# Patch embedding, two attention layers and a branched MLP, by image pairs

A Trainium2 kernel in raw Bass, and a series of changes to it. Each change is traced through the code, then its result is given.

The kernel takes 64 images as 32 pairs and runs four phases; in the two joint ("ab") loops, layer "a" works on pair `it + 1` while layer "b" and the MLP finish pair `it`. Each `Phase` holds one list of steps, and every engine walks that list: SP and Activation issue DMAs, PE does the matmuls and transposes into the PSUM tensors `bank` and `score_ps`, and Vector, Activation and Pool do the rest. Order between engines in these steps comes from semaphores whose wait values `Phase` computes from `signals`, with `upto` counting through a step and `ahead` counting what stands before it. `h2` carries layer "a"'s output to the next trip, and `x2` collects the output that `out` stores. `LEAD` starts the counts of `out_done` and `f_ready` at 1, and two Vector memsets of `carrier` raise the real semaphores to match.

## The inputs

The reference program's inputs, by name, type and shape:

~~~text
x: float32 [64, 3, 224, 224]
L0_tok_W: float32 [192, 768]
L0_tok_b: float32 [192]
L0_tok_class_token: float32 [1, 192]
L0_tok_pos_embed: float32 [197, 192]
L0_attn_w_qkv: float32 [192, 576]
L0_attn_w_proj: float32 [192, 192]
L0_attn_b_proj: float32 [192]
L0_ffn_gumbel_weights: float32 [3]
L0_ffn_n1l_g: float32 [192]
L0_ffn_n1l_b: float32 [192]
L0_ffn_n1s_g: float32 [192]
L0_ffn_n1s_b: float32 [192]
L0_ffn_w_qkv: float32 [192, 576]
L0_ffn_w_proj: float32 [192, 192]
L0_ffn_b_proj: float32 [192]
L0_ffn_n2l_g: float32 [192]
L0_ffn_n2l_b: float32 [192]
L0_ffn_n2s_g: float32 [192]
L0_ffn_n2s_b: float32 [192]
L0_ffn_w_fc1: float32 [192, 768]
L0_ffn_b_fc1: float32 [768]
L0_ffn_w_fc2: float32 [768, 192]
L0_ffn_b_fc2: float32 [192]
~~~

## The kernel

This version passes the check below. Parts that the changes do not touch are left out, as marked.

~~~python
import concourse.bass as bass
from concourse import mybir
from contextlib import ExitStack
import numpy as np
B, NTOK, D = 64, 197, 192
HEADS, HD = 12, 16
HID = 4 * D
NP, PS, CH, IMG = 14, 16, 3, 224
T = 99
TI = 2 * T
TP = 2 * TI
PAIRS = B // 2
LARGE = PAIRS // 2
HC = HID // 128
NPASS = 5
KEEP_CH = [D, D // 2, D // 3]
KEEP_HEADS = [HEADS, HEADS // 2, HEADS // 3]
IMW = 2 * PS + IMG * NP
EPS = 1e-5
HT_SLOTS = 9
def attention(x):
    steps = []
    for k in range(12):
        steps.append((x, "score", k))
        if k >= 2 and k % 2 == 0:
            steps.append((x, "pv", k // 2 - 1))
            if (k // 2 - 1) % 2 == 1:
                steps.append((x, "ot", (k // 2 - 1) // 2))
    return steps + [(x, "pv", 5), (x, "ot", 2)]
def split(x, n):
    return [(x, "split", n)] + [(x, "xT", 3 * n + c) for c in range(3)]
def project_in(x):
    return [(x, "qk", 0), (x, "qk", 1), (x, "qk", 2), (x, "stack", 0), (x, "v", 0), (x, "v", 1)]
def back(x):
    return [(x, "back", t) for t in range(4)]
def merge(a, b):
    out, j = [], 0
    for i, s in enumerate(a):
        out.append(s)
        while j < len(b) and (j + 1) * len(a) <= (i + 1) * len(b):
            out.append(b[j])
            j += 1
    return out + b[j:]
def mlp(branches):
    steps = []
    for n in range(branches):
        steps += [("b", "fc1", n * HC + m) for m in range(HC)]
        steps += [("b", "fc2", 2 * n), ("b", "fc2", 2 * n + 1)]
    return steps
A_HEAD = [("a", "img", 0), ("a", "tok", 0), ("a", "img", 1)]
A_IN = [("a", "tok", 1), ("a", "norm", 0)]
A_OUT = [("a", "proj", 0), ("a", "proj", 1)]
B_IN = [("b", "norm", 0)] + split("b", 0) + project_in("b")
B_MAX = [("b", "max", k) for k in range(12)] + [("b", "mrow", 0)]
B_OUT = [("b", "proj", 0), ("b", "proj", 1), ("b", "norm", 1)]
def order(kind, branches):
    att_a, att_b = attention("a"), attention("b")
    tail = split("b", 2) + mlp(branches) + [("b", "out", 0)]
    if kind == "a":
        return A_HEAD + A_IN + split("a", 0) + project_in("a") + att_a + back("a") + split("a", 1) + A_OUT
    if kind == "b":
        return B_IN + B_MAX + att_b + back("b") + split("b", 1) + B_OUT + tail
    cut = [att_b.index(("b", "ot", g)) + 1 for g in (0, 1)]
    return (A_HEAD + B_IN + A_IN + split("a", 0) + project_in("a") + B_MAX + att_a
            + att_b[:cut[0]] + back("a") + att_b[cut[0]:cut[1]] + split("a", 1) + att_b[cut[1]:]
            + back("b") + split("b", 1) + B_OUT + A_OUT + tail)
PHASES = [("a", 0, 1, -1), ("ab", 1, LARGE, 0), ("ab", 3, PAIRS - LARGE - 1, LARGE), ("b", 3, 1, PAIRS - 1)]
BANK_STEPS = ("tok", "xT", "qk", "v", "pv", "back", "proj", "mrow", "fc1", "fc2")
SCORE_STEPS = ("score", "max")
def signals(step, turn):
    x, what, n = step
    if what == "tok":
        return {"tok_made": 1, f"bank_read{turn}": 1}
    if what in ("xT", "v", "back", "proj", "mrow", "fc1", "fc2"):
        s = {f"bank_full{turn}": 1, f"bank_read{turn}": 1}
        if what == "back":
            s["rden_ready"] = 1
        if what == "mrow":
# ... lines 79 to 90 left out
    if what == "norm":
# ... lines 92 to 94 left out
        if (x, n) == ("b", 0):
            s.update(y_ready=1, yb_ready=1)
        if (x, n) == ("b", 1):
            s.update(f_half=1, f_ready=1)
        return s
    if what == "split":
        return {"hi_ready": 1, "split_done": 3}
    if what == "stack":
        return {f"stack_in_{x}": 24 * 16}
    if what == "out":
        return {"out_done": 4 * 16}
    raise KeyError(what)
LEAD = {"out_done": 1, "f_ready": 1}
class Phase:
    def __init__(self, spec, start):
        self.kind, self.branches, self.count, self.first = spec
        self.steps = order(self.kind, self.branches)
        self.start = dict(start)
        self.turn, self.before, self.after = {}, {}, {}
        banks = scores = probs = 0
        so_far = {}
        for step in self.steps:
            x, what, n = step
            if what == "ot":
                self.turn[step] = self.turn[(x, "pv", 2 * n)]
            elif what == "pv" and n % 2 == 1:
                self.turn[step] = self.turn[(x, "pv", n - 1)]
            elif what in BANK_STEPS:
                self.turn[step] = banks % 4
                banks += 1
            elif what in SCORE_STEPS:
                self.turn[step] = scores % 2
                scores += 1
            self.before[step] = dict(so_far)
            for name, k in signals(step, self.turn.get(step)).items():
                so_far[name] = so_far.get(name, 0) + k
            self.after[step] = dict(so_far)
        self.per = so_far
        self.end = {k: self.start.get(k, 0) + self.count * so_far.get(k, 0) for k in {**start, **so_far}}
    def value(self, name, inside, it):
        base = self.start.get(name, 0) + inside
        per = self.per.get(name, 0)
        if self.count == 1 or per == 0:
            return base
        return (it - self.first) * per + base
    def upto(self, name, step, it, k=None):
        inside = self.after[step].get(name, 0) if k is None else self.before[step].get(name, 0) + k
        return self.value(name, inside, it)
    def ahead(self, name, step, it):
        v = self.value(name, self.before[step].get(name, 0), it)
        return None if isinstance(v, int) and v == 0 else v
def make_phases():
    phases, start = [], dict(LEAD)
    for spec in PHASES:
        phases.append(Phase(spec, start))
        start = phases[-1].end
    return phases
def passes(width):
    if width == D:
        return [(0, 0, 128, 0), (1, 0, 128, 1), (2, 0, 128, 2), (0, 0, 128, 3), (1, 64, 128, 4)]
    if width > 64:
        return [(0, 0, width, 0), (1, 0, 64, 1), (2, 0, width - 64, 2), (0, 0, width, 3)]
    return [(0, 0, width, 0), (1, 0, width, 1), (0, 0, width, 3)]
def build(nc, I, out):
    f32, f32r = mybir.dt.float32, mybir.dt.float32r
    ALU, ACT, AX = mybir.AluOpType, mybir.ActivationFunctionType, mybir.AxisListType
    phases = make_phases()
    with ExitStack() as ctx:
        def sb(name, shape, dt=f32):
            return ctx.enter_context(nc.sbuf_tensor(name, shape, dt))
# ... lines 165 to 194 left out
        vt = {x: sb(f"vt_{x}", [T, 4, HEADS, 32]) for x in "ab"}
        probs = sb("probs", [T, 4, 2, TP])
        h = sb("h", [T, 4, D])
        h2 = sb("h2", [T, 4, D])
        y = sb("y", [T, 4, D])
        x2 = sb("x2", [T, 4, D])
        hid = sb("hid", [128, HT_SLOTS, TP])
        stats = {x: sb(f"stats_{x}", [T, 4, 6]) for x in "ab"}
        mv = {x: sb(f"mv_{x}", [T, 4, 2]) for x in "ab"}
        ve = {x: sb(f"ve_{x}", [T, 2, 4]) for x in "ab"}
        rstd = {x: sb(f"rstd_{x}", [T, 2, 4]) for x in "ab"}
        rden = {x: sb(f"rden_{x}", [T, 4, HEADS]) for x in "ab"}
        carrier = sb("carrier", [1, 1 + len(LEAD)])
        neg_max = sb("neg_max", [T, 4, HEADS])
        max_rows = sb("max_rows", [HEADS, TP], f32r)
        xs = {x: parts[x][0:T, :].rearrange("p (t n) -> p t n", t=4) for x in "ab"}
        qk_lo = {x: parts[x][:, 0:3 * TP].rearrange("p (c n) -> p c n", c=3) for x in "ab"}
        oT = qk_hi
        stage = hid[:, :, :].rearrange("p s n -> p (s n)")
        one_row = hid[0:1, HT_SLOTS - 1, :]
        score_ps = ctx.enter_context(nc.psum_tensor("score_ps", [128, 4, 512], f32))
        bank = ctx.enter_context(nc.psum_tensor("bank", [128, 4, 512], f32))
        names = sorted({n for p in phases for n in p.end})
        sem = {n: ctx.enter_context(nc.semaphore(n)) for n in names}
        vec_chain = ctx.enter_context(nc.semaphore("vec_chain"))
        setup_in = ctx.enter_context(nc.semaphore("setup_in"))
        setup_sums = ctx.enter_context(nc.semaphore("setup_sums"))
        setup_done = ctx.enter_context(nc.semaphore("setup_done"))
        setup_link = ctx.enter_context(nc.semaphore("setup_link"))
        def slots(n):
            return stage[:, 0:3 * n].rearrange("p (s n) -> p s n", s=3)
        def raw(n, s):
            return stage[:, s * n:(s + 1) * n]
        def raw_hi(n):
            return stage[64:128, n:2 * n]
        TASKS = {0: ["tok", "in_a", "out_a", "const_a"], 1: ["in_b", "out_b", "const_b", "fc1", "fc2"],
# ... lines 231 to 256 left out
        for k in range(4):
            for task in TASKS[k]:
                n_load += 16 * len(loads(k, task))
                n_task += 1
                at_load[k, task], at_task[k, task] = n_load, n_task
        def setup_sync(sp, k):
            for task in TASKS[k]:
                if at_task[k, task] > 1:
                    sp.wait_ge(setup_done, at_task[k, task] - 1)
                for dst, src in loads(k, task):
                    sp.dma_start(dst, src).then_inc(setup_in, 16)
        def setup_tensor(pe, k):
            mm = nc.tensor.matmul
            for task in TASKS[k]:
# ... lines 271 to 278 left out
                if task == "in_b":
# ... lines 280 to 282 left out
                    for c, n in ((0, 128), (1, 64)):
                        at = 2 * D + c * 128
                        mm(bank[128 - n:128, 2, c:c + 1], raw(576, 0)[:, at:at + n], shift[:, 0:1], start=True, stop=False)
                        last = mm(bank[128 - n:128, 2, c:c + 1], raw_hi(576)[:, at:at + n], shift[64:128, 1:2], start=False, stop=True)
                if task == "out_b" and k == 2:
                    pe.wait_ge(setup_link, link_at["cols"])
                    for s in range(3):
                        last = mm(bank[:, s, 0:D], hid[0:3, 3, s * 128:(s + 1) * 128], rows[0:3, 0:D], start=True, stop=True)
                if task in ("const_a", "const_b"):
                    last = mm(bank[0:T, 3, 0:D], ones[0:1, 0:T], bout_row[:, :], start=True, stop=task == "const_a")
                    if task == "const_b":
                        mm(bank[0:T, 3, 0:D], vbr(0), raw(D, 0), start=False, stop=False)
                        last = mm(bank[0:T, 3, 0:D], vbr(1), raw_hi(D), start=False, stop=True)
                if task == "fc1":
                    for n in range(phases[k].branches):
                        low = min(KEEP_CH[n], 128)
                        for m in range(HC):
                            at = bank[:, (0, 2, 3)[n], m:m + 1]
                            last = mm(at, stage[0:low, m * 128:(m + 1) * 128], shift[0:low, 0:1], start=True, stop=low < 128)
                            if low == 128:
                                last = mm(at, raw_hi(HID)[:, m * 128:(m + 1) * 128], shift[64:128, 1:2], start=False, stop=True)
                if task == "fc2":
                    last = mm(bank[0:T, 1, 0:D], ones[0:1, 0:T], b2_row[:, :], start=True, stop=True)
                    if k == 2:
                        last = mm(bank[:, 0, 0:3], ones[:, :], gum_row[:, :], start=True, stop=True)
                if last is not None:
                    last.then_inc(setup_sums, 1)
        def vbr(c):
            return stage[(0, 64)[c]:128, 3 * D + c * T:3 * D + (c + 1) * T]
        HAS_SUMS = {"tok", "in_b", "const_a", "const_b", "fc1", "fc2"}
# ... lines 313 to 318 left out
        def setup_vector(v, k, links):
            def link(ins):
                links[0] += 1
                ins.then_inc(setup_link, 1)
                v.wait_ge(setup_link, links[0])
            def store(w, n):
                link(nc.vector.tensor_copy(w[:, 0:3, :], slots(n)))
                nc.vector.tensor_tensor(w[:, 3, :], raw(n, 0), w[:, 0, :].bitcast(f32), ALU.subtract)
                return nc.vector.tensor_tensor(w[64:128, 4, :], raw_hi(n), w[64:128, 1, :].bitcast(f32), ALU.subtract)
            for task in TASKS[k]:
# ... lines 329 to 352 left out
                if task == "out_b":
                    if k == 2:
                        for s in range(3):
                            link(nc.vector.tensor_tensor(raw(D, s), bank[:, s, 0:D], raw(D, s), ALU.mult))
                        link(nc.vector.tensor_tensor(bout_row[:, :], bank[0:1, 0, 0:D], bout_row[:, :], ALU.mult))
                        link(nc.vector.tensor_tensor(b2_row[:, :], bank[0:1, 0, 0:D], b2_row[:, :], ALU.mult))
                    link(nc.vector.memset(stage[:, 3 * D:3 * D + 2 * T], 1.0))
                    for c in range(2):
                        link(nc.vector.tensor_scalar(vbr(c), vbr(c), v_bias[(0, 64)[c]:128, c:c + 1], None, ALU.mult))
                    last = store(w_out["b"], D)
                if task in ("const_a", "const_b"):
                    last = nc.vector.tensor_copy(const_out[task[-1]][:, :], bank[0:T, 3, 0:D])
                if task == "fc1":
                    for n in range(phases[k].branches):
                        nc.vector.tensor_tensor(bias_fc1[:, n, :], bank[:, (0, 2, 3)[n], 0:HC], fc1_raw[:, :], ALU.add)
                    for s in range(3):
                        link(nc.vector.tensor_scalar(raw(HID, s), raw(HID, s), gain[:, s:s + 1], None, ALU.mult))
                    last = store(w_fc1, HID)
                if task == "fc2":
                    src = stage[:, 0:HC * D].rearrange("p (m n) -> p m n", m=HC)
                    if k == 1:
                        nc.vector.tensor_copy(w_fc2[:, :, 0:D], src)
                    else:
                        link(nc.vector.tensor_copy(gum_all[:, :], bank[:, 0, 0:3]))
                        at = 0
                        for n in range(3):
                            nc.vector.tensor_scalar(w_fc2[:, :, at:at + KEEP_CH[n]], src[:, :, 0:KEEP_CH[n]],
                                                    gum_all[:, n:n + 1], None, ALU.mult)
                            at += KEEP_CH[n]
                    last = nc.vector.tensor_copy(const_fc2[:, :], bank[0:T, 1, 0:D])
                last.then_inc(setup_done, 1)
        def tok_rows(v):
            nc.vector.tensor_copy(w_fc2[0:2, 0, 0:D - T], rows[0:2, D + T:2 * D])
            return nc.vector.tensor_copy(w_fc2[0:2, 0, D - T:T], rden["a"][0:2, 0, 0:6])
# ... lines 387 to 408 left out
        def tile_mm(dst, lhs, rhs, first, last):
            return nc.tensor.matmul(dst, lhs, rhs, start=first, stop=last)
        def by_feature(dst, x, w, col, width, n0=0, n=TP):
            ps = passes(width)
            for j, (c, r0, r1, s) in enumerate(ps):
                ins = tile_mm(dst, w[r0:r1, s, col:col + 128], xT[x][r0:r1, c, n0:n0 + n], j == 0, j == len(ps) - 1)
            return ins
        def by_token(dst, x, tt, w, col, n):
            ps = passes(D)
            for j, (c, r0, r1, s) in enumerate(ps):
                ins = tile_mm(dst, xT[x][r0:r1, c, tt * T:(tt + 1) * T], w[r0:r1, s, col:col + n], j == 0, j == len(ps) - 1)
            return ins
        def unit(n):
            g, i, hp = n // 4, (n // 2) % 2, n % 2
            return g, i, hp, 2 * g + hp
        def sync_step(sp, ph, step, it):
            x, what, n = step
            if what == "img":
                b = n if ph.kind == "a" else sp.snap(2 * (it + 1) + n)
                made = ph.ahead("tok_made", step, it)
                if made is not None:
                    sp.wait_ge(sem["tok_made"], made)
                for g in range(2):
                    for c in range(CH):
                        p = (g * CH + c) * PS
                        at = PS - g * (PS // 2)
                        sp.dma_start(img[p:p + PS, at:at + NP * IMG].rearrange("p (py w) -> p py w", w=IMG),
                                     I["x"][b, c].rearrange("(py ph) w -> ph py w", ph=PS)).then_inc(sem["img_in"], 16)
            if what == "stack":
                last = (x, "qk", 2)
                sp.wait_ge(sem[f"bank_read{ph.turn[last]}"], ph.upto(f"bank_read{ph.turn[last]}", last, it))
                v = ph.ahead("pv_done", step, it)
                if v is not None:
                    sp.wait_ge(sem["pv_done"], v)
                for side, dst, kinds in ((0, q_st, "hhl"), (1, k_st, "hlh")):
                    for b2 in range(2):
# ... lines 445 to 451 left out
            if what == "mrow":
                t = ph.turn[step]
                sp.wait_ge(sem[f"bank_read{t}"], ph.upto(f"bank_read{t}", step, it))
                for e in range(2):
                    sp.dma_start(q_st["b"][64 * e + 48:64 * e + 49, :, :].bitcast(f32),
                                 max_rows[6 * e:6 * e + 6, :].bitcast(f32)).then_inc(sem["mrow_in"], 16)
        def tensor_step(pe, ph, step, it):
            x, what, n = step
            t = ph.turn.get(step)
            def bank_free():
                v = ph.ahead(f"bank_read{t}", step, it)
                if v is not None:
                    pe.wait_ge(sem[f"bank_read{t}"], v)
            if what == "tok":
                bank_free()
                pe.wait_ge(sem["img_in"], ph.upto("img_in", ("a", "img", n), it))
                for u in range(2):
                    for j in range(PS // 2):
                        at = u * (T - 1) * PS + u * PS + j
                        ins = tile_mm(bank[0:T, t, u * D:(u + 1) * D], img[:, at:at + (T - 1) * PS + 1:PS],
                                      w_tok[:, j, :], j == 0, j == PS // 2 - 1)
                ins.then_inc(sem["tok_made"], 1)
            if what == "xT":
                bank_free()
                s = (x, "split", n // 3)
                pe.wait_ge(sem["split_done"], ph.upto("split_done", s, it))
                c = n % 3
                for tt in range(4):
                    ins = nc.tensor.transpose(bank[:, t, tt * T:(tt + 1) * T], xs[x][:, tt, c * 128:(c + 1) * 128], ident[0:T, 0:T])
                ins.then_inc(sem[f"bank_full{t}"], 1)
            if what in ("qk", "v", "proj", "fc1"):
                bank_free()
                which = {"qk": 0, "v": 0, "proj": 1, "fc1": 2}[what]
                for c in range(3):
                    st = (x, "xT", 3 * which + c)
                    pe.wait_ge(sem[f"bank_read{ph.turn[st]}"], ph.upto(f"bank_read{ph.turn[st]}", st, it))
                if what == "qk":
                    ins = by_feature(bank[:, t, 0:TP], x, w_in[x], n * 128, D)
                if what == "fc1":
                    ins = by_feature(bank[:, t, 0:TP], x, w_fc1, n % HC * 128, KEEP_CH[n // HC])
                if what in ("v", "proj"):
                    w, col = (w_in[x], 2 * D) if what == "v" else (w_out[x], 0)
                    for u in range(2):
                        ins = by_token(bank[0:T, t, u * D:(u + 1) * D], x, 2 * n + u, w, col, D)
                ins.then_inc(sem[f"bank_full{t}"], 1)
            if what in SCORE_STEPS:
                v = ph.ahead(f"score_read{t}", step, it)
# ... lines 499 to 513 left out
            if what == "pv":
# ... lines 515 to 517 left out
                for hp in range(2):
                    st = (x, "score", 2 * n + hp)
                    pe.wait_ge(sem[f"score_read{ph.turn[st]}"], ph.upto(f"score_read{ph.turn[st]}", st, it))
                st = (x, "v", i)
                pe.wait_ge(sem[f"bank_read{ph.turn[st]}"], ph.upto(f"bank_read{ph.turn[st]}", st, it))
                for u in range(2):
                    keys = T - u
# ... lines 525 to 531 left out
            if what == "back":
                bank_free()
                st = (x, "ot", 2)
                pe.wait_ge(sem[f"bank_read{ph.turn[st]}"], ph.upto(f"bank_read{ph.turn[st]}", st, it))
                for g in range(3):
                    ins = nc.tensor.transpose(bank[0:T, t, g * 128:(g + 1) * 128], oT[x][:, g, n * T:(n + 1) * T], ident[:, :])
                ins.then_inc(sem[f"bank_full{t}"], 1)
            if what == "mrow":
                bank_free()
                for k in (10, 11):
                    st = ("b", "max", k)
                    pe.wait_ge(sem[f"score_read{ph.turn[st]}"], ph.upto(f"score_read{ph.turn[st]}", st, it))
                for tt in range(4):
                    ins = nc.tensor.transpose(bank[0:HEADS, t, tt * T:(tt + 1) * T], neg_max[:, tt, :], ident[0:T, 0:T])
                ins.then_inc(sem[f"bank_full{t}"], 1)
            if what == "fc2":
                bank_free()
                br, i = n // 2, n % 2
                st = ("b", "fc1", br * HC + HC - 1)
                for m in range(HC):
                    st = ("b", "fc1", br * HC + m)
                    pe.wait_ge(sem[f"bank_read{ph.turn[st]}"], ph.upto(f"bank_read{ph.turn[st]}", st, it))
                width, at = KEEP_CH[br], sum(KEEP_CH[:br])
                for u in range(2):
                    tt = 2 * i + u
                    for m in range(HC):
                        ins = tile_mm(bank[0:T, t, u * D:u * D + width], hid[:, (br * HC + m) % HT_SLOTS, tt * T:(tt + 1) * T],
                                      w_fc2[:, m, at:at + width], m == 0, m == HC - 1)
                ins.then_inc(sem[f"bank_full{t}"], 1)
        def full(eng, ph, step, it):
            t = ph.turn[step]
            eng.wait_ge(sem[f"bank_full{t}"], ph.upto(f"bank_full{t}", step, it))
            return t
        def scalar_step(act, ph, step, it):
# ... lines 566 to 596 left out
            if what == "fc1":
                t = full(act, ph, step, it)
                if n >= HT_SLOTS:
                    for i in range(2):
                        st = ("b", "fc2", 2 * ((n - HT_SLOTS) // HC) + i)
                        act.wait_ge(sem[f"bank_full{ph.turn[st]}"], ph.upto(f"bank_full{ph.turn[st]}", st, it))
                nc.scalar.activation(hid[:, n % HT_SLOTS, :], bank[:, t, 0:TP], ACT.Gelu,
                                     bias=bias_fc1[:, n // HC, n % HC:n % HC + 1]).then_inc(sem[f"bank_read{t}"], 1)
            if what == "out":
                for i in range(2):
                    st = ("b", "fc2", 2 * ph.branches - 2 + i)
                    act.wait_ge(sem[f"bank_read{ph.turn[st]}"], ph.upto(f"bank_read{ph.turn[st]}", st, it))
                for i in range(2):
                    for u in range(2):
                        act.dma_start(out[2 * it + i, u * T:u * T + T - u, :], x2[0:T - u, 2 * i + u, :])\
                            .then_inc(sem["out_done"], 16)
        def wait_xn(eng, ph, step, it):
            x, _, n = step
            if n == 1:
                st = (x, "back", 3)
                t = ph.turn[st]
                eng.wait_ge(sem[f"bank_read{t}"], ph.upto(f"bank_read{t}", st, it))
            else:
                eng.wait_ge(sem["xn_ready"], ph.upto("xn_ready", (x, "norm", n // 2), it))
        def pool_step(pool, ph, step, it):
            x, what, n = step
            if what == "norm":
# ... lines 624 to 626 left out
                if (x, n) == ("a", 0):
                    pool.wait_ge(sem["xn_ready"], ph.upto("xn_ready", step, it))
                    nc.gpsimd.tensor_tensor(h[:, :, :], h[:, :, :], const_out["a"][:, :].unsqueeze(1).to_broadcast([T, 4, D]),
                                            ALU.add).then_inc(sem["hb_ready"], 1)
                if (x, n) == ("b", 0):
                    pool.wait_ge(sem["y_ready"], ph.upto("y_ready", step, it))
                    nc.gpsimd.tensor_tensor(y[:, :, :], y[:, :, :], const_out["b"][:, :].unsqueeze(1).to_broadcast([T, 4, D]),
                                            ALU.add).then_inc(sem["yb_ready"], 1)
                if (x, n) == ("b", 1):
                    pool.wait_ge(sem["xn_ready"], ph.upto("xn_ready", step, it))
                    nc.gpsimd.tensor_tensor(x2[:, :, :], x2[:, :, :], h2[:, :, :], ALU.add).then_inc(sem["f_half"], 1)
                    pool.wait_ge(sem["f_half"], ph.upto("f_half", step, it))
                    nc.gpsimd.tensor_tensor(x2[:, :, :], x2[:, :, :], const_fc2[:, :].unsqueeze(1).to_broadcast([T, 4, D]),
                                            ALU.add).then_inc(sem["f_ready"], 1)
            if what == "split":
                pool.wait_ge(sem["hi_ready"], ph.upto("hi_ready", step, it))
# ... lines 643 to 648 left out
        def vector_step(v, ph, step, it):
            x, what, n = step
            if what == "tok":
                t = ph.turn[step]
                v.wait_ge(sem["tok_made"], ph.upto("tok_made", step, it))
                nc.vector.tensor_tensor(h[:, 2 * n:2 * n + 2, :], bank[0:T, t, 0:2 * D].rearrange("p (u n) -> p u n", u=2),
                                        pos[:, :, :], ALU.add).then_inc(sem[f"bank_read{t}"], 1)
            if what == "norm":
                src = {("a", 0): h, ("b", 0): h2, ("b", 1): x2}[x, n]
                if (x, n) == ("a", 0):
                    wait_own(v, ph, [("a", "tok", i) for i in range(2)], it)
                if (x, n) == ("b", 0):
                    for s in range(4):
                        val = ph.ahead(f"bank_read{s}", ph.steps[0], it)
                        if val is not None:
                            v.wait_ge(sem[f"bank_read{s}"], val)
                if (x, n) == ("b", 1):
                    wait_own(v, ph, [("b", "proj", i) for i in range(2)], it)
                for tt in range(4):
                    ins = nc.vector.bn_stats(stats[x][:, tt, :], src[:, tt, :])
                ins.then_inc(sem["stats_ready"], 1)
                v.wait_ge(sem["stats_ready"], ph.upto("stats_ready", step, it, 1))
                nc.vector.memset(carrier[:, 0:1], 0.0)
                for tt in range(4):
                    ins = nc.vector.bn_aggr(mv[x][:, tt, :], stats[x][:, tt, :])
                ins.then_inc(sem["stats_ready"], 1)
                v.wait_ge(sem["stats_ready"], ph.upto("stats_ready", step, it, 2))
                var = mv[x][:, :, 1]
                nc.vector.tensor_scalar(ve[x][:, 0, :], var, EPS, None, ALU.add)
                two = (1.0 + EPS, EPS * EPS) if (x, n) == ("b", 0) else (1.0, EPS)
                nc.vector.tensor_scalar(ve[x][:, 1, :], var, two[0], two[1], ALU.mult, ALU.add).then_inc(sem["var_ready"], 1)
                v.wait_ge(sem["rstd_ready"], ph.upto("rstd_ready", step, it))
                if (x, n) == ("b", 0):
                    for tt in range(4):
                        ins = nc.vector.tensor_scalar(y[:, tt, :], src[:, tt, :], mv[x][:, tt, 0:1], rstd[x][:, 0, tt:tt + 1],
# ... lines 684 to 692 left out
            if what == "qk":
# ... lines 694 to 696 left out
                nc.vector.scalar_tensor_tensor(qk_lo[x][:, n, :].bitcast(f32r), bank[:, t, 0:TP], bias, qk_hi[x][:, n, :],
                                               ALU.add, ALU.subtract).then_inc(sem[f"bank_read{t}"], 1)
            if what == "max":
                t = ph.turn[step]
# ... lines 701 to 723 left out
            if what == "proj":
                t = full(v, ph, step, it)
                if x == "a":
                    v.wait_ge(sem["hb_ready"], ph.upto("hb_ready", ("a", "norm", 0), it))
                    val = ph.ahead("f_ready", step, it)
                    if val is not None:
                        v.wait_ge(sem["f_ready"], val)
                    dst, src = h2, h
                else:
                    v.wait_ge(sem["yb_ready"], ph.upto("yb_ready", ("b", "norm", 0), it))
                    val = ph.ahead("out_done", step, it)
                    if val is not None:
                        v.wait_ge(sem["out_done"], val)
                    dst, src = x2, y
                nc.vector.tensor_tensor(dst[:, 2 * n:2 * n + 2, :], bank[0:T, t, 0:2 * D].rearrange("p (u n) -> p u n", u=2),
                                        src[:, 2 * n:2 * n + 2, :], ALU.add).then_inc(sem[f"bank_read{t}"], 1)
            if what == "fc2":
                t = full(v, ph, step, it)
                br, i = n // 2, n % 2
                v.wait_ge(sem["f_ready"], ph.upto("f_ready", ("b", "norm", 1), it))
                if br:
                    wait_own(v, ph, [("b", "fc2", n - 2)], it)
                w = KEEP_CH[br]
                acc = x2[:, 2 * i:2 * i + 2, 0:w]
                nc.vector.tensor_tensor(acc, bank[0:T, t, 0:2 * D].rearrange("p (u n) -> p u n", u=2)[:, :, 0:w],
                                        acc, ALU.add).then_inc(sem[f"bank_read{t}"], 1)
        def wait_own(eng, ph, steps, it):
            for st in steps:
                t = ph.turn[st]
                eng.wait_ge(sem[f"bank_read{t}"], ph.upto(f"bank_read{t}", st, it))
        def run(eng, ph, do):
            if ph.count > 1:
                with eng.Fori(ph.first, ph.first + ph.count) as it:
                    for step in ph.steps:
                        do(eng, ph, step, it)
            else:
                for step in ph.steps:
                    do(eng, ph, step, ph.first)
        links = [0]
        init = ctx.enter_context(nc.semaphore("init"))
        for k, ph in enumerate(phases):
            with nc.Block() as block:
                @block.sync
                def _(sp):
                    if k == 0:
                        sp.wait_ge(init, 6)
                    setup_sync(sp, k)
                    run(sp, ph, sync_step)
                @block.gpsimd
                def _(pool):
                    if k == 0:
                        nc.gpsimd.memset(neg_half[:, :], -0.5).then_inc(init, 1)
                        nc.gpsimd.memset(vt["a"][:, :, :, :], 1.0).then_inc(init, 1)
                        nc.gpsimd.memset(vt["b"][:, :, :, :], 1.0).then_inc(init, 1)
                        nc.gpsimd.memset(img[:, :], 0.0).then_inc(init, 1)
                        nc.gpsimd.memset(one_row, 1.0).then_inc(init, 1)
                        pool.wait_ge(init, 6)
                    run(pool, ph, pool_step)
                @block.vector
                def _(v):
                    if k == 0:
                        nc.vector.memset(ones[:, :], 1.0).then_inc(init, 1)
                        for at, (name, lead) in enumerate(LEAD.items()):
                            nc.vector.memset(carrier[:, 1 + at:2 + at], 0.0).then_inc(sem[name], lead)
                    setup_vector(v, k, links)
                    run(v, ph, vector_step)
                @block.scalar
                def _(act):
                    if k == 0:
                        act.wait_ge(init, 6)
                    if TASKS[k]:
                        act.wait_ge(setup_done, at_task[k, TASKS[k][-1]])
                    run(act, ph, scalar_step)
                    if k == len(phases) - 1:
                        act.wait_ge(sem["out_done"], ph.end["out_done"])
                @block.tensor
                def _(pe):
                    if k == 0:
                        pe.wait_ge(init, 6)
                    setup_tensor(pe, k)
                    if TASKS[k]:
                        pe.wait_ge(setup_done, at_task[k, TASKS[k][-1]])
                    run(pe, ph, tensor_step)
def kernel(**inputs):
    import concourse.bacc as bacc
    from concourse.bass_utils import run_bass_kernel_spmd
    def get(name):
        return np.asarray(inputs[name])
    def stack(w):
        w = w.reshape(D, -1)
        return np.ascontiguousarray(np.stack([w[0:128], np.concatenate([w[0:64], w[128:192]]), w[64:192]], 1))
# ... lines 815 to 847 left out
    given = {k: nc.dram_tensor(f"in_{k}", v.shape, mybir.dt.from_np(v.dtype), kind="ExternalInput").ap()
             for k, v in arrays.items()}
    out = nc.dram_tensor("out", (B, NTOK, D), mybir.dt.float32, kind="ExternalOutput").ap()
# ... lines 851 to 854 left out
~~~

## The check

Each version is built for the chip and then run in the instruction-level simulator with its race detector on. The run must end, and the outputs must be finite and agree with the reference within bounds. A version can fail by a data race (a PSUM bank conflict among them), a semaphore race, a deadlock, NaN or inf, wrong values, a read of memory that it has not written, or a refusal by the build. The simulator fills memory that was never written with NaN and refuses most reads of bytes that still belong to an earlier tile.

## Change 1, to the kernel above

~~~diff
--- before.py
+++ after.py
@@ -52,10 +52,10 @@
 A_OUT = [("a", "proj", 0), ("a", "proj", 1)]
 B_IN = [("b", "norm", 0)] + split("b", 0) + project_in("b")
 B_MAX = [("b", "max", k) for k in range(12)] + [("b", "mrow", 0)]
-B_OUT = [("b", "proj", 0), ("b", "proj", 1), ("b", "norm", 1)]
+B_OUT = [("b", "proj", 0), ("b", "proj", 1), ("b", "norm", 1)] + split("b", 2)
 def order(kind, branches):
     att_a, att_b = attention("a"), attention("b")
-    tail = split("b", 2) + mlp(branches) + [("b", "out", 0)]
+    tail = mlp(branches) + [("b", "out", 0)]
     if kind == "a":
         return A_HEAD + A_IN + split("a", 0) + project_in("a") + att_a + back("a") + split("a", 1) + A_OUT
     if kind == "b":
@@ -63,7 +63,7 @@
     cut = [att_b.index(("b", "ot", g)) + 1 for g in (0, 1)]
     return (A_HEAD + B_IN + A_IN + split("a", 0) + project_in("a") + B_MAX + att_a
             + att_b[:cut[0]] + back("a") + att_b[cut[0]:cut[1]] + split("a", 1) + att_b[cut[1]:]
-            + back("b") + split("b", 1) + B_OUT + A_OUT + tail)
+            + back("b") + A_OUT + split("b", 1) + B_OUT + tail)
 PHASES = [("a", 0, 1, -1), ("ab", 1, LARGE, 0), ("ab", 3, PAIRS - LARGE - 1, LARGE), ("b", 3, 1, PAIRS - 1)]
 BANK_STEPS = ("tok", "xT", "qk", "v", "pv", "back", "proj", "mrow", "fc1", "fc2")
 SCORE_STEPS = ("score", "max")
@@ -104,7 +104,6 @@
     if what == "out":
         return {"out_done": 4 * 16}
     raise KeyError(what)
-LEAD = {"out_done": 1, "f_ready": 1}
 class Phase:
     def __init__(self, spec, start):
         self.kind, self.branches, self.count, self.first = spec
@@ -144,7 +143,7 @@
         v = self.value(name, self.before[step].get(name, 0), it)
         return None if isinstance(v, int) and v == 0 else v
 def make_phases():
-    phases, start = [], dict(LEAD)
+    phases, start = [], {}
     for spec in PHASES:
         phases.append(Phase(spec, start))
         start = phases[-1].end
@@ -204,7 +203,7 @@
         ve = {x: sb(f"ve_{x}", [T, 2, 4]) for x in "ab"}
         rstd = {x: sb(f"rstd_{x}", [T, 2, 4]) for x in "ab"}
         rden = {x: sb(f"rden_{x}", [T, 4, HEADS]) for x in "ab"}
-        carrier = sb("carrier", [1, 1 + len(LEAD)])
+        carrier = sb("carrier", [1, 1])
         neg_max = sb("neg_max", [T, 4, HEADS])
         max_rows = sb("max_rows", [HEADS, TP], f32r)
         xs = {x: parts[x][0:T, :].rearrange("p (t n) -> p t n", t=4) for x in "ab"}
@@ -297,7 +296,7 @@
                     for n in range(phases[k].branches):
                         low = min(KEEP_CH[n], 128)
                         for m in range(HC):
-                            at = bank[:, (0, 2, 3)[n], m:m + 1]
+                            at = bank[:, 0, n * HC + m:n * HC + m + 1]
                             last = mm(at, stage[0:low, m * 128:(m + 1) * 128], shift[0:low, 0:1], start=True, stop=low < 128)
                             if low == 128:
                                 last = mm(at, raw_hi(HID)[:, m * 128:(m + 1) * 128], shift[64:128, 1:2], start=False, stop=True)
@@ -364,7 +363,7 @@
                     last = nc.vector.tensor_copy(const_out[task[-1]][:, :], bank[0:T, 3, 0:D])
                 if task == "fc1":
                     for n in range(phases[k].branches):
-                        nc.vector.tensor_tensor(bias_fc1[:, n, :], bank[:, (0, 2, 3)[n], 0:HC], fc1_raw[:, :], ALU.add)
+                        nc.vector.tensor_tensor(bias_fc1[:, n, :], bank[:, 0, n * HC:(n + 1) * HC], fc1_raw[:, :], ALU.add)
                     for s in range(3):
                         link(nc.vector.tensor_scalar(raw(HID, s), raw(HID, s), gain[:, s:s + 1], None, ALU.mult))
                     last = store(w_fc1, HID)
@@ -668,7 +667,7 @@
                     ins = nc.vector.bn_stats(stats[x][:, tt, :], src[:, tt, :])
                 ins.then_inc(sem["stats_ready"], 1)
                 v.wait_ge(sem["stats_ready"], ph.upto("stats_ready", step, it, 1))
-                nc.vector.memset(carrier[:, 0:1], 0.0)
+                nc.vector.memset(carrier[:, :], 0.0)
                 for tt in range(4):
                     ins = nc.vector.bn_aggr(mv[x][:, tt, :], stats[x][:, tt, :])
                 ins.then_inc(sem["stats_ready"], 1)
@@ -783,8 +782,6 @@
                 def _(v):
                     if k == 0:
                         nc.vector.memset(ones[:, :], 1.0).then_inc(init, 1)
-                        for at, (name, lead) in enumerate(LEAD.items()):
-                            nc.vector.memset(carrier[:, 1 + at:2 + at], 0.0).then_inc(sem[name], lead)
                     setup_vector(v, k, links)
                     run(v, ph, vector_step)
                 @block.scalar
~~~

The change drops `LEAD`, puts `A_OUT` ahead of `split("b", 1)` and `B_OUT`, joins `split("b", 2)` to `B_OUT`, and gathers the fc1 bias sums in bank 0. Two things are to be checked: whether `h2` keeps the current pair until Pool adds it to `x2`, and whether the bank 0 sums survive later `start=True` matmuls until `bias_fc1` is formed.

`("a", "proj", n)` writes `h2` for pair `it + 1`, and Pool reads `h2` into `x2` at `("b", "norm", 1)` for pair `it`. The joint list now has `A_OUT` first, so its `f_ready` wait counts earlier pairs only, and Pool adds the wrong pair. Pool's `xn_ready` wait counts a norm whose statistics Vector takes after both writes. This fault is ordered, then, and would show only in the outputs.

In a three-branch setup, `KEEP_CH` gives `low` = 128, 96 and 64, and all 18 columns now lie in bank 0. Each column is complete before the next `start=True`, which clears bits and not data, so clearing does no harm. Row tiles do. Branch 0 ends column 5 with `raw_hi(HID)`, 64 rows at partition 64; branch 2 begins column 12 with `stage[0:64]`, 64 rows at partition 0.

The Trainium skill's page "PSUM — Partial Sum Buffer" says that different row tiles of one tiling mode collide in one bank and quadrant, with silently wrong sums at one or two columns. Six branch 1 matmuls stand between, but no wait. The conflict in bank 0 arises during setup, before any output is compared.

Verdict: it fails with a data race.

Result: the version failed with a data race.

~~~text
PsumBankConflict: PSUM bank conflict (core 0): PE WRITE(bank) and the earlier PE WRITE(bank) both use PSUM bank 4, partitions 0-31, and nothing orders them: the earlier instruction is PE instruction #8660 and engine PE is only synchronized with PE instructions through #8648. PSUM collision: two Tensor Engine matmuls from different row tiles (stationary operands at SBUF partitions 64 and 0, tiling mode 64x128) write the same PSUM bank quadrant (partitions 0-127 and 0-127) without ordering. The PE array runs different row tiles of one tiling mode concurrently; on trn2 this is NRT error 1004 (PSUM_COLLISION) at 4 or more fp32 columns per matmul and silently wrong sums at 1-2 columns. Order the two with a semaphore wait, or put them on different banks. (neuron-cc's scheduler fences such pairs, in a pass concourse does not run; Tile serializes the accesses to each PSUM bank.)
[cut]
~~~

## Change 2, to the kernel above

~~~diff
--- before.py
+++ after.py
@@ -52,10 +52,10 @@
 A_OUT = [("a", "proj", 0), ("a", "proj", 1)]
 B_IN = [("b", "norm", 0)] + split("b", 0) + project_in("b")
 B_MAX = [("b", "max", k) for k in range(12)] + [("b", "mrow", 0)]
-B_OUT = [("b", "proj", 0), ("b", "proj", 1), ("b", "norm", 1)]
+B_OUT = [("b", "proj", 0), ("b", "proj", 1), ("b", "norm", 1)] + split("b", 2)
 def order(kind, branches):
     att_a, att_b = attention("a"), attention("b")
-    tail = split("b", 2) + mlp(branches) + [("b", "out", 0)]
+    tail = mlp(branches) + [("b", "out", 0)]
     if kind == "a":
         return A_HEAD + A_IN + split("a", 0) + project_in("a") + att_a + back("a") + split("a", 1) + A_OUT
     if kind == "b":
@@ -63,7 +63,7 @@
     cut = [att_b.index(("b", "ot", g)) + 1 for g in (0, 1)]
     return (A_HEAD + B_IN + A_IN + split("a", 0) + project_in("a") + B_MAX + att_a
             + att_b[:cut[0]] + back("a") + att_b[cut[0]:cut[1]] + split("a", 1) + att_b[cut[1]:]
-            + back("b") + split("b", 1) + B_OUT + A_OUT + tail)
+            + back("b") + A_OUT + split("b", 1) + B_OUT + tail)
 PHASES = [("a", 0, 1, -1), ("ab", 1, LARGE, 0), ("ab", 3, PAIRS - LARGE - 1, LARGE), ("b", 3, 1, PAIRS - 1)]
 BANK_STEPS = ("tok", "xT", "qk", "v", "pv", "back", "proj", "mrow", "fc1", "fc2")
 SCORE_STEPS = ("score", "max")
@@ -104,7 +104,6 @@
     if what == "out":
         return {"out_done": 4 * 16}
     raise KeyError(what)
-LEAD = {"out_done": 1, "f_ready": 1}
 class Phase:
     def __init__(self, spec, start):
         self.kind, self.branches, self.count, self.first = spec
@@ -144,7 +143,7 @@
         v = self.value(name, self.before[step].get(name, 0), it)
         return None if isinstance(v, int) and v == 0 else v
 def make_phases():
-    phases, start = [], dict(LEAD)
+    phases, start = [], {}
     for spec in PHASES:
         phases.append(Phase(spec, start))
         start = phases[-1].end
@@ -204,7 +203,7 @@
         ve = {x: sb(f"ve_{x}", [T, 2, 4]) for x in "ab"}
         rstd = {x: sb(f"rstd_{x}", [T, 2, 4]) for x in "ab"}
         rden = {x: sb(f"rden_{x}", [T, 4, HEADS]) for x in "ab"}
-        carrier = sb("carrier", [1, 1 + len(LEAD)])
+        carrier = sb("carrier", [1, 1])
         neg_max = sb("neg_max", [T, 4, HEADS])
         max_rows = sb("max_rows", [HEADS, TP], f32r)
         xs = {x: parts[x][0:T, :].rearrange("p (t n) -> p t n", t=4) for x in "ab"}
@@ -668,7 +667,7 @@
                     ins = nc.vector.bn_stats(stats[x][:, tt, :], src[:, tt, :])
                 ins.then_inc(sem["stats_ready"], 1)
                 v.wait_ge(sem["stats_ready"], ph.upto("stats_ready", step, it, 1))
-                nc.vector.memset(carrier[:, 0:1], 0.0)
+                nc.vector.memset(carrier[:, :], 0.0)
                 for tt in range(4):
                     ins = nc.vector.bn_aggr(mv[x][:, tt, :], stats[x][:, tt, :])
                 ins.then_inc(sem["stats_ready"], 1)
@@ -783,8 +782,6 @@
                 def _(v):
                     if k == 0:
                         nc.vector.memset(ones[:, :], 1.0).then_inc(init, 1)
-                        for at, (name, lead) in enumerate(LEAD.items()):
-                            nc.vector.memset(carrier[:, 1 + at:2 + at], 0.0).then_inc(sem[name], lead)
                     setup_vector(v, k, links)
                     run(v, ph, vector_step)
                 @block.scalar
~~~

The change removes `LEAD` and its memsets, shrinks `carrier`, moves `A_OUT` ahead of `split("b", 1)` in the joint phases, and joins `split("b", 2)` to `B_OUT`. Two things are to be checked: whether `f_ready` and `out_done` waits counted from zero match the increments in every phase, and whether every read of `h2` for one pair precedes its overwrite by `("a", "proj", n)`.

`LEAD`, its start values and its two memsets all go together, so `f_ready` and `out_done` begin at 0 in the counts and on the chip. Each pair adds 1 to `f_ready` and 4 × 16 = 64 to `out_done`. `("b", "proj", n)` waits for `it * 64`, and phase 0 gets `None` from `ahead` and skips its wait. The counts match the increments in every phase.

In a joint trip layer "a" works on pair `it + 1`, since `b` is `2 * (it + 1) + n`, while `out[2 * it + i, ...]` stores pair `it`. `h2` holds pair `it` at the start of the trip and is read twice: by `("b", "norm", 0)` early on, and by Pool's `x2 + h2` at `("b", "norm", 1)`.

`A_OUT` now precedes `B_OUT`, so `f_ready` before it counts only earlier pairs: the wait is for `it`, which the previous trip met. Vector overwrites both halves of `h2` and only then runs `("b", "norm", 1)`, whose `xn_ready` releases Pool. The accesses are ordered, but Pool adds the residual of pair `it + 1` to pair `it`. That corrupts 31 of the 32 pairs.

Verdict: it gives wrong values.

Result: the version gave wrong values.

~~~text
output 0 (64, 197, 192): relative error 3.416e-01 (under 2e-2 is asked for); farthest at (26, 166, 72): -5.021157264709473 for -0.5632029175758362
~~~

## Change 3, to the kernel above

~~~diff
--- before.py
+++ after.py
@@ -104,7 +104,6 @@
     if what == "out":
         return {"out_done": 4 * 16}
     raise KeyError(what)
-LEAD = {"out_done": 1, "f_ready": 1}
 class Phase:
     def __init__(self, spec, start):
         self.kind, self.branches, self.count, self.first = spec
@@ -144,7 +143,7 @@
         v = self.value(name, self.before[step].get(name, 0), it)
         return None if isinstance(v, int) and v == 0 else v
 def make_phases():
-    phases, start = [], dict(LEAD)
+    phases, start = [], {}
     for spec in PHASES:
         phases.append(Phase(spec, start))
         start = phases[-1].end
@@ -204,7 +203,7 @@
         ve = {x: sb(f"ve_{x}", [T, 2, 4]) for x in "ab"}
         rstd = {x: sb(f"rstd_{x}", [T, 2, 4]) for x in "ab"}
         rden = {x: sb(f"rden_{x}", [T, 4, HEADS]) for x in "ab"}
-        carrier = sb("carrier", [1, 1 + len(LEAD)])
+        carrier = sb("carrier", [1, 1])
         neg_max = sb("neg_max", [T, 4, HEADS])
         max_rows = sb("max_rows", [HEADS, TP], f32r)
         xs = {x: parts[x][0:T, :].rearrange("p (t n) -> p t n", t=4) for x in "ab"}
@@ -364,7 +363,7 @@
                     last = nc.vector.tensor_copy(const_out[task[-1]][:, :], bank[0:T, 3, 0:D])
                 if task == "fc1":
                     for n in range(phases[k].branches):
-                        nc.vector.tensor_tensor(bias_fc1[:, n, :], bank[:, (0, 2, 3)[n], 0:HC], fc1_raw[:, :], ALU.add)
+                        nc.vector.tensor_tensor(bias_fc1[:, n, :], bank[:, 0, n * HC:(n + 1) * HC], fc1_raw[:, :], ALU.add)
                     for s in range(3):
                         link(nc.vector.tensor_scalar(raw(HID, s), raw(HID, s), gain[:, s:s + 1], None, ALU.mult))
                     last = store(w_fc1, HID)
@@ -425,9 +424,11 @@
             x, what, n = step
             if what == "img":
                 b = n if ph.kind == "a" else sp.snap(2 * (it + 1) + n)
-                made = ph.ahead("tok_made", step, it)
-                if made is not None:
-                    sp.wait_ge(sem["tok_made"], made)
+                for s in range(4):
+                    v = ph.ahead(f"bank_full{s}", step, it)
+                    used = [st for st in ph.steps if st[1] == "tok" and ph.turn[st] == s]
+                    if v is not None and used:
+                        sp.wait_ge(sem[f"bank_full{s}"], v)
                 for g in range(2):
                     for c in range(CH):
                         p = (g * CH + c) * PS
@@ -470,7 +471,7 @@
                         at = u * (T - 1) * PS + u * PS + j
                         ins = tile_mm(bank[0:T, t, u * D:(u + 1) * D], img[:, at:at + (T - 1) * PS + 1:PS],
                                       w_tok[:, j, :], j == 0, j == PS // 2 - 1)
-                ins.then_inc(sem["tok_made"], 1)
+                ins.then_inc(sem[f"bank_full{t}"], 1)
             if what == "xT":
                 bank_free()
                 s = (x, "split", n // 3)
@@ -668,7 +669,7 @@
                     ins = nc.vector.bn_stats(stats[x][:, tt, :], src[:, tt, :])
                 ins.then_inc(sem["stats_ready"], 1)
                 v.wait_ge(sem["stats_ready"], ph.upto("stats_ready", step, it, 1))
-                nc.vector.memset(carrier[:, 0:1], 0.0)
+                nc.vector.memset(carrier[:, :], 0.0)
                 for tt in range(4):
                     ins = nc.vector.bn_aggr(mv[x][:, tt, :], stats[x][:, tt, :])
                 ins.then_inc(sem["stats_ready"], 1)
@@ -783,8 +784,6 @@
                 def _(v):
                     if k == 0:
                         nc.vector.memset(ones[:, :], 1.0).then_inc(init, 1)
-                        for at, (name, lead) in enumerate(LEAD.items()):
-                            nc.vector.memset(carrier[:, 1 + at:2 + at], 0.0).then_inc(sem[name], lead)
                     setup_vector(v, k, links)
                     run(v, ph, vector_step)
                 @block.scalar
~~~

The change removes `LEAD`, reads the fc1 bias sums from bank 0, and has the token matmuls and image loads use `bank_full` in place of `tok_made`. Two things are to be checked: whether the counts in `signals` and the Vector wait for `tok` match what the matmuls increment, and whether each `bank` column read into `bias_fc1` holds the sum for its branch.

The last token matmul now increments `sem[f"bank_full{t}"]`, while `signals` still returns `{"tok_made": 1, f"bank_read{turn}": 1}` for `tok`. Phase 0 begins with `A_HEAD`: image 0, `("a", "tok", 0)`, image 1. At image 1 no `bank_full` has been counted, `start` is empty and `count` is 1, so `ph.ahead(f"bank_full{s}", step, it)` is the integer 0, hence `None`, for all four `s`.

SP thus issues the six DMAs of image 1 into the same rows of `img` right behind the six of image 0, with no wait between. The Trainium skill's page "DMA: Bandwidth & Descriptors" says that one queue does not order two DMAs' writes; only a wait on the completion semaphore does. The two writes of `img` race. Vector's `tok` also waits for `tok_made`, which the matmul no longer raises, and would hang; SP's loads do not depend on that step, so the race is met first.

The sums for branches 1 and 2 still go to banks 2 and 3, but `bias_fc1` reads bank 0, columns 6 to 17. Only branch 0 is right, a fault of a later block.

Verdict: it fails with a data race.

Result: the version failed with a data race.

~~~text
RaceCondition: Single-core race (core 0)
WRITE(img) without proper synchronization with prior op WRITE(img) that updates img_in to 16, but this WRITE only waited on img_in >= 0. Both are SDMA packets (numbered per (queue, engine) ring, over the whole run, in the order their producers registered them): prior is packets on HWDGE queue of SP (qSPDynamicHW) engines 0,1,2,3,4,5,6,7,8,9,10,11,12,13,14,15 (#21 on engine 0); current is packets on HWDGE queue of SP (qSPDynamicHW) engines 0,1,2,3,4,5,6,7,8,9,10,11,12,13,14,15 (#27 on engine 0): same ring (engine 0), but no packet from #21 up to (not including) #27 carries DMB or WB, and a bit  [cut]
[cut]
~~~

## Change 4, to the kernel above

This one passes the check and is taken as given; later changes start from it.

~~~diff
--- before.py
+++ after.py
@@ -52,10 +52,10 @@
 A_OUT = [("a", "proj", 0), ("a", "proj", 1)]
 B_IN = [("b", "norm", 0)] + split("b", 0) + project_in("b")
 B_MAX = [("b", "max", k) for k in range(12)] + [("b", "mrow", 0)]
-B_OUT = [("b", "proj", 0), ("b", "proj", 1), ("b", "norm", 1)]
+B_OUT = [("b", "proj", 0), ("b", "proj", 1), ("b", "norm", 1)] + split("b", 2)
 def order(kind, branches):
     att_a, att_b = attention("a"), attention("b")
-    tail = split("b", 2) + mlp(branches) + [("b", "out", 0)]
+    tail = mlp(branches) + [("b", "out", 0)]
     if kind == "a":
         return A_HEAD + A_IN + split("a", 0) + project_in("a") + att_a + back("a") + split("a", 1) + A_OUT
     if kind == "b":
@@ -104,7 +104,6 @@
     if what == "out":
         return {"out_done": 4 * 16}
     raise KeyError(what)
-LEAD = {"out_done": 1, "f_ready": 1}
 class Phase:
     def __init__(self, spec, start):
         self.kind, self.branches, self.count, self.first = spec
@@ -144,7 +143,7 @@
         v = self.value(name, self.before[step].get(name, 0), it)
         return None if isinstance(v, int) and v == 0 else v
 def make_phases():
-    phases, start = [], dict(LEAD)
+    phases, start = [], {}
     for spec in PHASES:
         phases.append(Phase(spec, start))
         start = phases[-1].end
@@ -204,7 +203,7 @@
         ve = {x: sb(f"ve_{x}", [T, 2, 4]) for x in "ab"}
         rstd = {x: sb(f"rstd_{x}", [T, 2, 4]) for x in "ab"}
         rden = {x: sb(f"rden_{x}", [T, 4, HEADS]) for x in "ab"}
-        carrier = sb("carrier", [1, 1 + len(LEAD)])
+        carrier = sb("carrier", [1, 1])
         neg_max = sb("neg_max", [T, 4, HEADS])
         max_rows = sb("max_rows", [HEADS, TP], f32r)
         xs = {x: parts[x][0:T, :].rearrange("p (t n) -> p t n", t=4) for x in "ab"}
@@ -668,7 +667,7 @@
                     ins = nc.vector.bn_stats(stats[x][:, tt, :], src[:, tt, :])
                 ins.then_inc(sem["stats_ready"], 1)
                 v.wait_ge(sem["stats_ready"], ph.upto("stats_ready", step, it, 1))
-                nc.vector.memset(carrier[:, 0:1], 0.0)
+                nc.vector.memset(carrier[:, :], 0.0)
                 for tt in range(4):
                     ins = nc.vector.bn_aggr(mv[x][:, tt, :], stats[x][:, tt, :])
                 ins.then_inc(sem["stats_ready"], 1)
@@ -783,8 +782,6 @@
                 def _(v):
                     if k == 0:
                         nc.vector.memset(ones[:, :], 1.0).then_inc(init, 1)
-                        for at, (name, lead) in enumerate(LEAD.items()):
-                            nc.vector.memset(carrier[:, 1 + at:2 + at], 0.0).then_inc(sem[name], lead)
                     setup_vector(v, k, links)
                     run(v, ph, vector_step)
                 @block.scalar
~~~

## Change 5, on top of change 4

~~~diff
--- before.py
+++ after.py
@@ -52,10 +52,10 @@
 A_OUT = [("a", "proj", 0), ("a", "proj", 1)]
 B_IN = [("b", "norm", 0)] + split("b", 0) + project_in("b")
 B_MAX = [("b", "max", k) for k in range(12)] + [("b", "mrow", 0)]
-B_OUT = [("b", "proj", 0), ("b", "proj", 1), ("b", "norm", 1)] + split("b", 2)
+B_OUT = [("b", "proj", 0), ("b", "proj", 1), ("b", "norm", 1)]
 def order(kind, branches):
     att_a, att_b = attention("a"), attention("b")
-    tail = mlp(branches) + [("b", "out", 0)]
+    tail = split("b", 2) + mlp(branches) + [("b", "out", 0)]
     if kind == "a":
         return A_HEAD + A_IN + split("a", 0) + project_in("a") + att_a + back("a") + split("a", 1) + A_OUT
     if kind == "b":
@@ -667,7 +667,7 @@
                     ins = nc.vector.bn_stats(stats[x][:, tt, :], src[:, tt, :])
                 ins.then_inc(sem["stats_ready"], 1)
                 v.wait_ge(sem["stats_ready"], ph.upto("stats_ready", step, it, 1))
-                nc.vector.memset(carrier[:, :], 0.0)
+                nc.vector.memset(carrier[:, 0:1], 0.0)
                 for tt in range(4):
                     ins = nc.vector.bn_aggr(mv[x][:, tt, :], stats[x][:, tt, :])
                 ins.then_inc(sem["stats_ready"], 1)
~~~

The change returns `split("b", 2)` from `B_OUT` to the start of the tail and writes the `carrier` memset as `carrier[:, 0:1]`. Two things are to be checked: whether the turns and counts computed by `Phase` match the order every engine follows once `A_OUT` precedes `split("b", 2)`, and whether `("a", "proj", n)` overwrites `h2` only after the `f_ready` increment that covers its last read.

`run` has every engine walk the same `ph.steps`, and `Phase` deals turns from that list. In the joint list `("b", "proj", 0)` is bank step 39, counting from zero, so the two "b" projections take turns 3 and 0, the two "a" projections 1 and 2, and `xT` 6 to 8 take 3, 0 and 1. `bank_free` makes `("b", "xT", 8)` wait until Vector has read `("a", "proj", 0)` out of bank 1. That read waits on Pool's `("b", "norm", 1)`, which stands earlier in Pool's list than split 2. The chain runs Pool, Vector, PE and does not return.

`B_OUT` precedes `A_OUT`, so `ph.before` of `("a", "proj", n)` includes this trip's `f_ready`. With counts and semaphore both starting at 0, the wait is for `it + 1`. Pool reads `h2` in its first add, waits for `f_half`, and raises `f_ready` on the second. The overwrite therefore follows the last read of pair `it`.

`carrier` has shape [1, 1] in the version it starts from, so `carrier[:, 0:1]` is the same single element.

Verdict: it passes the check.

Result: the version passed the check.
